# A change to a kernel

A Trainium2 kernel in raw Bass. Each change is traced through the code before it is run; then its result is given, and at the end why.

## The inputs

From the reference program:

~~~python
kernel_name = 'mk_adaln_d1_jaxref_r8_4765b1'
~~~

The reference program's inputs, by name, type and shape:

~~~text
L0_attn_hidden_states: float32 [8, 256, 256]
L0_attn_Wq: float32 [256, 32, 64]
L0_attn_bq: float32 [32, 64]
L0_attn_Wk: float32 [256, 8, 64]
L0_attn_bk: float32 [8, 64]
L0_attn_Wv: float32 [256, 8, 64]
L0_attn_bv: float32 [8, 64]
L0_attn_Wo: float32 [32, 64, 256]
L0_attn_bo: float32 [256]
L0_attn_sinks: float32 [32]
L0_ffn_gate_w: float32 [256, 64]
L0_ffn_bias: float32 [64]
L0_ffn_w_gate: float32 [64, 256, 96]
L0_ffn_w_up: float32 [64, 256, 96]
L0_ffn_w_down: float32 [64, 96, 256]
L0_ffn_ws_gate: float32 [256, 96]
L0_ffn_ws_up: float32 [256, 96]
L0_ffn_ws_down: float32 [96, 256]
L0_c: float32 [8, 256]
L0_wmod: float32 [256, 1536]
~~~

## The kernel

This version passes the check below. Parts that the changes do not touch are left out, as marked.

~~~python
from contextlib import ExitStack
import numpy as np
import concourse.bass as bass
from concourse import mybir
F32, F32R, BF16, U32, I32 = (mybir.dt.float32, mybir.dt.float32r, mybir.dt.bfloat16,
                             mybir.dt.uint32, mybir.dt.int32)
ALU = mybir.AluOpType
ACT = mybir.ActivationFunctionType
AX = mybir.AxisListType
P = 128
B, S, M = 8, 256, 256
H, HKV, D = 32, 8, 64
R = H // HKV
NT = S // P
# ... lines 15 to 21 left out
E, K, F = 64, 6, 96
G, KG = 8, 4
CAP = 2 * (2 * 128 * K // E)
# ... lines 25 to 90 left out
def build(nc, t):
# ... lines 92 to 94 left out
    with ExitStack() as ctx:
# ... lines 96 to 100 left out
        slot_weight = sb("slot_weight", [P, B * NT, K])
# ... lines 102 to 105 left out
        with ExitStack() as c:
            def sa(name, shape, dt=F32):
                return sb(name, shape, dt, c)
            k = dict(
                x=x, ident=ident, slot_index=slot_index, slot_weight=slot_weight,
# ... lines 111 to 128 left out
        experts(nc, t, w, x, ident, slot_index, slot_weight, xbuf, ybuf, mod_dram)
# ... lines 130 to 136 left out
def setup(nc, t, k, late, zero, xbuf, mod_dram):
    with ExitStack() as c:
        def sb(name, shape, dt=F32):
            return c.enter_context(nc.sbuf_tensor(name, shape, dt))
        def sem(name):
            return c.enter_context(nc.semaphore(name))
# ... lines 143 to 160 left out
        small_in, x_in, mod_in = (sem(n) for n in ("small_in", "x_in", "mod_in"))
        w_in = [sem(f"w_in{g}") for g in range(HKV)]
        const_in, zeroed = sem("const_in"), sem("zeroed")
        cond_exp, cond_step, cond_turned, cond_copied = (sem(n) for n in ("cond_exp", "cond_step", "cond_turned", "cond_copied"))
        mod_done, mod_step, mod_out, hi_done, lo_done = (sem(n) for n in ("mod_done", "mod_step", "mod_out", "hi_done", "lo_done"))
        stat_step, std_done, eps_set, neg_done, idr_done = (sem(n) for n in ("stat_step", "std_done", "eps_set", "neg_done", "idr_done"))
# ... lines 167 to 218 left out
        def _(dve):
            link_count = [0]
            def link(ins):
                link_count[0] += 1
                ins.then_inc(cond_step, 1)
# ... lines 224 to 228 left out
            link(nc.vector.tensor_tensor(cond_s[:], cond_e[:], cond[:], ALU.mult))
# ... lines 230 to 244 left out
            nc.vector.tensor_scalar(sign[:], gates, 0.0, 2.0, ALU.is_ge, ALU.mult).then_inc(mod_step, 1)
            nc.vector.scalar_tensor_tensor(size[:], gates, -1.0, gates, ALU.mult, ALU.max).then_inc(mod_step, 1)
# ... lines 247 to 250 left out
            nc.vector.tensor_tensor(gates, size[:], sign[:], ALU.mult).then_inc(mod_step, 2)
# ... lines 252 to 255 left out
            link(nc.vector.tensor_tensor(nwt[:], rstd[:], rstd[:], ALU.mult))
            link(nc.vector.tensor_scalar_add(std[:], mv[:, :, 1], EPS))
            link(nc.vector.tensor_tensor(nwt[:], nwt[:], std[:], ALU.mult))
            link(nc.vector.tensor_scalar(nwt[:], nwt[:], -0.5, 1.5, ALU.mult, ALU.add))
            link(nc.vector.tensor_tensor(rstd[:], rstd[:], nwt[:], ALU.mult))
            link(nc.vector.scalar_tensor_tensor(nmr[:], mv[:, :, 0], -1.0, rstd[:], ALU.mult, ALU.mult))
# ... lines 262 to 285 left out
def attention(nc, t, k, w, late, xbuf, mod_dram):
    x, ident = k["x"], k["ident"]
    tickets = Tickets()
    with ExitStack() as c:
# ... lines 290 to 293 left out
        def sem(name):
            return c.enter_context(nc.semaphore(name))
# ... lines 296 to 349 left out
        match = sb("match", [P, K, E])
        kmiss = sb("kmiss", [P, NT, 8])
        scatter_index = sb("scatter_index", [P, NT, 8], U32)
        has_slot = sb("has_slot", [P, NT, K], BF16)
        any_slot = sb("any_slot", [1, NT, K])
# ... lines 355 to 361 left out
        mod_a_in, mod_b_in, gate_a_in = sem("mod_a_in"), sem("mod_b_in"), sem("gate_a_in")
        preset, h_scaled, h_mult, h_ready, ht_hi_done, ht_ready = (
            sem(n) for n in ("preset", "h_scaled", "h_mult", "h_ready", "ht_hi_done", "ht_ready"))
        proj_done, proj_read, v_read, sin_done, cos_done, roped, qk_hi_done, qk_lo_done, key_again_done = (
            sem(n) for n in ("proj_done", "proj_read", "v_read", "sin_done", "cos_done", "roped", "qk_hi_done", "qk_lo_done", "key_again_done"))
        filled = [sem(f"filled{i}") for i in range(2)]
        drained = [sem(f"drained{i}") for i in range(2)]
        scores_done, row_max_done, neg_max_done, sink_arg_done, probs_done, sink_exp_done = (
            sem(n) for n in ("scores_done", "row_max_done", "neg_max_done", "sink_arg_done", "probs_done", "sink_exp_done"))
        pv_done, denom_done, heads_done, op_done = (sem(n) for n in ("pv_done", "denom_done", "heads_done", "op_done"))
        attn_read, attn_gated, x1_done, norm_step, seed_done, h2_scaled, h2_mult, h2_done = (
            sem(n) for n in ("attn_read", "attn_gated", "x1_done", "norm_step", "seed_done", "h2_scaled", "h2_mult", "h2_done"))
        sg_exp, rs_copied, sg_step, hs_step, shared_gated, x_done = (
            sem(n) for n in ("sg_exp", "rs_copied", "sg_step", "hs_step", "shared_gated", "x_done"))
        route_step, sel_done, pos_copied, scattered, index_done = (
            sem(n) for n in ("route_step", "sel_done", "pos_copied", "scattered", "index_done"))
        slots_flagged, scatters_counted = sem("slots_flagged"), sem("scatters_counted")
# ... lines 379 to 407 left out
        def norm2_modulate(eng, b):
            eng.wait_ge(h2_scaled, 2 * b + 2)
            eng.wait_ge(mod_b_in, 16 * (b + 1))
            eng.tensor_tensor(h2[:], h2[:], mod_b[:, 1:2].to_broadcast((P, NT, M)), ALU.mult).then_inc(h2_mult, 1)
            eng.wait_ge(h2_mult, b + 1)
            eng.tensor_tensor(h2[:], h2[:], mod_b[:, 0:1].to_broadcast((P, NT, M)), ALU.add).then_inc(h2_done, 1)
        @block.sync
        def _(sp):
            def load_a(b):
                sp.dma_start(mod_a[:], mod_dram[bass.ds(b, 1), 0:2].to_broadcast((P, 2, M))).then_inc(mod_a_in, 16)
            def load_gate(b):
                sp.dma_start(gate_a[:], mod_dram[bass.ds(b, 1), 2:3].to_broadcast((P, 1, M))).then_inc(gate_a_in, 16)
            def load_b(b):
                sp.dma_start(mod_b[:], mod_dram[bass.ds(b, 1), 3:6].to_broadcast((P, 3, M))).then_inc(mod_b_in, 16)
# ... lines 422 to 442 left out
        def _(pool):
            def norm_modulate(b):
# ... lines 445 to 449 left out
                nc.gpsimd.tensor_tensor(h_norm[:], h_norm[:], mod_a[:, 1:2].to_broadcast((P, NT, M)), ALU.mult)\
                    .then_inc(h_mult, 1)
                pool.wait_ge(h_mult, b + 1)
                nc.gpsimd.tensor_tensor(h_norm[:], h_norm[:], mod_a[:, 0:1].to_broadcast((P, NT, M)), ALU.add)\
                    .then_inc(h_ready, 2)
            def rope_cos(n, i):
# ... lines 456 to 458 left out
                nc.gpsimd.tensor_tensor(rope_a[:, i].rearrange("p (h d) -> p h d", d=D),
                                        qk_raw[:, i].rearrange("p (h d) -> p h d", d=D),
                                        k["cos"][:, i:i + 1].to_broadcast((P, R + 1, D)), ALU.mult).then_inc(cos_done, 1)
            def rope_add(n, i):
                pool.wait_ge(cos_done, 2 * n + i + 1)
                pool.wait_ge(sin_done, 2 * n + i + 1)
                nc.gpsimd.tensor_tensor(rope_a[:, i], rope_a[:, i], rope_b[:, i], ALU.add).then_inc(roped, 1)
# ... lines 466 to 470 left out
            def residual(b):
                pool.wait_ge(attn_read, b + 1)
                pool.wait_ge(gate_a_in, 16 * (b + 1))
                nc.gpsimd.tensor_tensor(attn[:], attn[:], gate_a[:].to_broadcast((P, NT, M)), ALU.mult)\
                    .then_inc(attn_gated, 1)
                wait_apart(pool, attn_gated, b + 1)
                xb = x[:, bass.ds(b * NT, NT)]
                nc.gpsimd.tensor_tensor(xb, xb, attn[:], ALU.add).then_inc(x1_done, 1)
            def shared_act(b):
                pool.wait_ge(sg_step, 3 * b + 3)
                pool.wait_ge(rs_copied, b + 1)
                nc.gpsimd.tensor_tensor(hs[:], sg[:, :, E:], rs[:, :, E:E + F], ALU.mult).then_inc(hs_step, 1)
                pool.wait_ge(hs_step, 2 * b + 1)
                nc.gpsimd.tensor_tensor(hs[:], hs[:], rs[:, :, E + F:], ALU.mult).then_inc(hs_step, 1)
            def add_shared(b):
                wait_apart(pool, shared_gated, b + 1)
                xb = x[:, bass.ds(b * NT, NT)]
                nc.gpsimd.tensor_tensor(xb, xb, shared[:], ALU.add).then_inc(x_done, 1)
            def scatter_rows(i, j):
                nc.gpsimd.indirect_dma_start(
                    xbuf, bass.IndirectOffsetOnAxis(ap=scatter_index[:, i, j:j + 1], axis=0),
# ... lines 492 to 498 left out
            pairs = [(i, j) for i in range(NT) for j in range(K)]
# ... lines 500 to 533 left out
            def end():
                shared_act(B - 1)
                pool.wait_ge(scatters_counted, 3)
                counts = [pool.value_load(n_scatters[0:1, i:i + 1], min_val=0, max_val=K) for i in range(NT)]
                for i, j in pairs:
                    with pool.If(counts[i] > j):
                        scatter_rows(i, j)
                add_shared(B - 1)
                pool.wait_ge(scattered, 16 * (NT * K * (B - 1) + counts[0] + counts[1]))
            rounds(pool, step, start, end)
        @block.scalar
        def _(act):
# ... lines 546 to 548 left out
            def norm_scale(b):
                if not isinstance(b, int) or b > 0:
                    act.wait_ge(ht_ready, b)
                for i in range(NT):
                    nc.scalar.activation(h_norm[:, i], x[:, bass.ds(b * NT + i, 1)], ACT.Identity,
                                         bias=k["nmr"][:, bass.ds(b * NT + i, 1)],
                                         scale=k["rstd"][:, bass.ds(b * NT + i, 1)]).then_inc(h_scaled, 1)
# ... lines 556 to 569 left out
            def positions_out(section, b, fb):
# ... lines 571 to 576 left out
                act.sem_inc(drained[bank], 1)
# ... lines 578 to 585 left out
            def norm2_scale(b):
                act.wait_ge(norm_step, NORM_STEPS * (b + 1))
                if not isinstance(b, int) or b > 0:
                    act.wait_ge(scattered, 16 * NT * K * b)
                for i in range(NT):
                    nc.scalar.activation(h2[:, i], x[:, bass.ds(b * NT + i, 1)], ACT.Identity,
# ... lines 592 to 656 left out
        def _(dve):
# ... lines 658 to 660 left out
            def ht_low(section, name, b, nb):
# ... lines 662 to 666 left out
                dve.sem_inc(drained[bank], 1)
            def add_bias(n, g, quad, i):
# ... lines 669 to 671 left out
                nc.vector.tensor_tensor(qk_raw[:, i], pj[:, 0:RW], k["bias"][:, g, 0:RW], ALU.add)\
                    .then_inc(proj_read, 1)
                nc.vector.tensor_tensor(v[:, quad, i, 0:D], pj[:, RW:GW], k["bias"][:, g, RW:GW], ALU.add)\
                    .then_inc(v_read, 1)
            def rope_sin(n, i):
# ... lines 677 to 682 left out
                nc.vector.tensor_tensor(b2, q2, sn, ALU.mult).then_inc(sin_done, 1)
# ... lines 684 to 687 left out
            def negate_maxima(n, g, par, i):
                dve.wait_ge(row_max_done, 2 * (2 * n + i) + 2)
                nc.vector.scalar_tensor_tensor(neg_max[:, par, i], row_max[:, par, i], -1.0,
                                               k["neg_sink"][:, g], ALU.mult, ALU.min).then_inc(neg_max_done, 1)
            def sink_exponents(n, g, par):
                dve.wait_ge(neg_max_done, 2 * n + 2)
                nc.vector.tensor_tensor(sink_arg[:, par], neg_max[:, par],
                                        k["sink"][:, g:g + 1].to_broadcast((P, NT, R)), ALU.add)\
                    .then_inc(sink_arg_done, 1)
            def normalise(n, par, i):
# ... lines 698 to 701 left out
                nc.vector.tensor_tensor(d, full[:, :, D:D + 1], sink_exp[:, par, i].unsqueeze(2), ALU.add)\
# ... lines 703 to 706 left out
                nc.vector.tensor_tensor(heads[:, par, i].rearrange("p (h d) -> p h d", d=D), full[:, :, 0:D],
                                        d.to_broadcast((P, R, D)), ALU.mult).then_inc(heads_done, 1)
            def attention_out(b):
# ... lines 710 to 714 left out
                nc.vector.tensor_tensor(attn[:], op[:], k["bo"][:].unsqueeze(1).to_broadcast((P, NT, M)), ALU.add)\
                    .then_inc(attn_read, 1)
            class Chain:
                def __init__(self, semaphore, total):
                    self.semaphore, self.total, self.done = semaphore, total, 0
                def __call__(self, fb, *instructions):
                    for ins in instructions:
                        ins.then_inc(self.semaphore, 1)
# ... lines 723 to 728 left out
            def norm2_stats(b):
# ... lines 730 to 732 left out
                norm(b, *[nc.vector.bn_stats(st2[:, i], x[:, bass.ds(b * NT + i, 1)]) for i in two])
                norm(b, *[nc.vector.bn_aggr(mv2[:, i], st2[:, i]) for i in two])
            def norm2_guess(b):
# ... lines 736 to 738 left out
                norm(b, nc.vector.tensor_scalar(y2[:].bitcast(I32), z2[:].bitcast(I32), -1.0, float(SEED),
                                                ALU.mult, ALU.add))
            def norm2_newton(b):
                norm(b, nc.vector.tensor_tensor(z2[:], y2[:], y2[:], ALU.mult))
                norm(b, nc.vector.scalar_tensor_tensor(z2[:], z2[:], -0.5, var2[:], ALU.mult, ALU.mult))
                norm(b, nc.vector.scalar_tensor_tensor(y2[:], z2[:], 1.5, y2[:], ALU.add, ALU.mult))
            def norm2_shift(b):
                norm(b, nc.vector.scalar_tensor_tensor(nmr2[:], mv2[:, :, 0], -1.0, y2[:], ALU.mult, ALU.mult))
# ... lines 747 to 754 left out
            def release_rs(section, b, fb):
                bank, _, _ = tickets.use(section, "RS", b)
                dve.wait_ge(rs_copied, fb + 1)
                dve.sem_inc(drained[bank], 1)
# ... lines 759 to 761 left out
            def route_bests(fb):
                pick(fb, nc.vector.tensor_tensor(sbias[:], sg[:, :, 0:E], k["r_bias"][:].unsqueeze(1).to_broadcast((P, NT, E)), ALU.add))
                pick(fb, *[nc.vector.max(top2[:, i, g], sbias[:, i, g * 8:g * 8 + 8]) for i in two for g in range(G)])
            def route_groups(fb):
                pick(fb, nc.vector.tensor_tensor(gscore[:, :, 0:G], top2[:, :, :, 0], top2[:, :, :, 1], ALU.add))
# ... lines 767 to 769 left out
            def route_candidates(fb):
                pick(fb, nc.vector.tensor_tensor(gmask[:], grep[:, :, 0:G], gscore[:, :, 0:G], ALU.not_equal))
                pick(fb, nc.vector.tensor_scalar(gneg[:], gmask[:], -1.0, BIG, ALU.add, ALU.mult),
                     nc.vector.tensor_tensor(each(cand), each(sbias), gmask[:].unsqueeze(3).to_broadcast(full), ALU.mult))
                pick(fb, nc.vector.tensor_tensor(each(cand), each(cand), gneg[:].unsqueeze(3).to_broadcast(full), ALU.add))
            def route_experts(fb):
                pick(fb, *[nc.vector.max(etop[:, i], cand[:, i]) for i in two])
                pick(fb, nc.vector.memset(etop[:, :, K:], -BIG))
                pick(fb, *[nc.vector.match_replace(erep[:, i], etop[:, i], cand[:, i], -2.0 * BIG) for i in two])
                pick(fb, nc.vector.tensor_tensor(erep[:], erep[:], cand[:], ALU.not_equal))
                pick(fb, nc.vector.tensor_tensor(each(sel), each(erep), gmask[:].unsqueeze(3).to_broadcast(full), ALU.mult))
                dve.sem_inc(sel_done, 1)
            def route_weights(fb):
                pick(fb, nc.vector.tensor_tensor(weight[:], sg[:, :, 0:E], sel[:], ALU.mult))
                pick(fb, nc.vector.tensor_reduce(wsum[:], weight[:], AX.X, ALU.add))
                pick(fb, nc.vector.reciprocal(wsum[:], wsum[:]))
                pick(fb, nc.vector.scalar_tensor_tensor(weight[:], weight[:], ROUTE_SCALE,
                                                        wsum[:].unsqueeze(2).to_broadcast((P, NT, E)), ALU.mult, ALU.mult))
            def route_slots(fb):
                dve.wait_ge(pos_copied, fb + 1)
                pick(fb, nc.vector.scalar_tensor_tensor(valid[:], pos[:], float(CAP), sel[:], ALU.is_lt, ALU.mult),
                     nc.vector.tensor_tensor(key[:], pos[:], k["slot_base"][:].unsqueeze(1).to_broadcast((P, NT, E)), ALU.add),
                     nc.vector.tensor_tensor(taken[:], taken[:], sel[:, 0], ALU.add))
                pick(fb, nc.vector.tensor_tensor(key[:], key[:], valid[:], ALU.mult),
                     nc.vector.tensor_tensor(weight[:], weight[:], valid[:], ALU.mult),
                     nc.vector.tensor_tensor(taken[:], taken[:], sel[:, 1], ALU.add))
                pick(fb, *[nc.vector.max(ktop[:, i], key[:, i]) for i in two])
            def route_index(fb):
                if not isinstance(fb, int) or fb > 0:
                    dve.wait_ge(scattered, 16 * NT * K * fb)
                pick(fb, nc.vector.tensor_scalar(kmiss[:], ktop[:], 0.0, 1.0e6, ALU.is_equal, ALU.mult))
                pick(fb, nc.vector.scalar_tensor_tensor(kmiss[:], ktop[:], -1.0, kmiss[:], ALU.add, ALU.add))
                pick(fb, nc.vector.tensor_copy(scatter_index[:], kmiss[:]),
                     nc.vector.tensor_copy(k["slot_index"][:, bass.ds(fb * NT, NT)], kmiss[:]))
                dve.sem_inc(index_done, 1)
            def count_scatters():
                nc.vector.tensor_scalar(has_slot[:], kmiss[:, :, 0:K], float(SLOTS), None, ALU.is_lt).then_inc(slots_flagged, 1)
                bank = await_full(dve, "end", "COUNT", 0)
                nc.vector.tensor_scalar(any_slot[:], tb[bank][0:1, 0:NT * K].rearrange("o (i k) -> o i k", i=NT), 0.0, None,
                                        ALU.is_gt).then_inc(scatters_counted, 1)
                dve.wait_ge(scatters_counted, 1)
                dve.sem_inc(drained[bank], 1)
                nc.vector.tensor_reduce(counts_f[:], any_slot[:], AX.X, ALU.add).then_inc(scatters_counted, 1)
                dve.wait_ge(scatters_counted, 2)
                nc.vector.tensor_copy(n_scatters[:], counts_f[:]).then_inc(scatters_counted, 1)
            def route_match(fb, i):
                wide = (P, K, E)
                pick(fb, nc.vector.tensor_tensor(match[:], key[:, i:i + 1].to_broadcast(wide),
                                                 ktop[:, i, 0:K].unsqueeze(2).to_broadcast(wide), ALU.is_equal))
                pick(fb, nc.vector.tensor_tensor(match[:], match[:], weight[:, i:i + 1].to_broadcast(wide), ALU.mult))
                pick(fb, nc.vector.tensor_reduce(k["slot_weight"][:, bass.ds(fb * NT + i, 1)], match[:].unsqueeze(1),
                                                 AX.X, ALU.add))
            def shared_out(section, b, fb):
# ... lines 823 to 825 left out
                nc.vector.tensor_tensor(shared[:], tb[bank][:, :].rearrange("p (i m) -> p i m", i=NT),
                                        mod_b[:, 2:3].to_broadcast((P, NT, M)), ALU.mult).then_inc(shared_gated, 1)
                dve.wait_ge(shared_gated, fb + 1)
                dve.sem_inc(drained[bank], 1)
# ... lines 830 to 931 left out
        def _(pe):
# ... lines 933 to 1126 left out
                pe.wait_ge(preset, 1)
                turn_norm("start", "H", 0, 0)
                for n in range(2):
                    for i in range(NT):
                        project(0, n, n, i)
                for i in range(NT):
                    turn_q("start", f"Q{i}", 0, 0, 0, i)
                turn_k("start", "KT", 0, 0, 0)
                for name in ("Q1", "KT"):
                    await_drained(pe, "start", name, 0)
            def end():
                turn_norm2("end", 0, B - 1)
                router("end", 0)
                turn_shared("end", 0, B - 1)
                shared_down("end", 0)
                positions("end", 0, B - 1)
                pe.wait_ge(slots_flagged, 1)
                bank = claim("end", "COUNT", 0)
                nc.tensor.matmul(tb[bank][0:1, 0:NT * K], k["ones_b"][:, 0:1], has_slot[:].rearrange("p i k -> p (i k)"),
                                 start=True, stop=True).then_inc(filled[bank], 1)
            rounds(pe, step, start, end)
NORM_STEPS = 2 * NT + 3 + 3 * 3 + 1
ROUTE_STEPS = (1 + NT * G) + (1 + NT + 1 + NT) + (1 + 2 + 1) + (NT + 1 + NT + 1 + 1) + 4 \
    + (3 + 3 + NT) + (1 + 1 + 2) + 3 * NT
CHUNK = 4
CS = CHUNK * CAP
RING = 4
NCHUNK = E // CHUNK
HALF = CS // 2
PAIR_ROWS = P // 2
def expert_weights(nc, ctx, base, end):
    w = dict(gate_up=[], down=[],
             gate_up_in=[ctx.enter_context(nc.semaphore(f"gate_up_in{i}")) for i in range(RING)],
             down_in=[ctx.enter_context(nc.semaphore(f"down_in{i}")) for i in range(RING)])
    at = base
    for r in range(RING):
        w["gate_up"].append(nc.alloc_sbuf_tensor_at(f"w_gate_up{r}", [P, 2, CHUNK, KM * F], F32, offset=at))
        at += 2 * CHUNK * KM * F * 4
        w["down"].append(nc.alloc_sbuf_tensor_at(f"w_down{r}", [F, CHUNK, M], F32, offset=at))
        at += CHUNK * M * 4
    assert at <= end
    return w
def load_gate_up(sp, t, w, a, r):
    e = bass.ds(a * CHUNK, CHUNK)
    for u, name in enumerate(("w_gate", "w_up")):
        sp.dma_start(w["gate_up"][r][:, u], t[name].rearrange("e (p k) f -> p e (k f)", k=KM)[:, e])\
            .then_inc(w["gate_up_in"][r], 16)
def load_down(sp, t, w, a, r):
    sp.dma_start(w["down"][r][:], t["w_down"].rearrange("e f m -> f e m")[:, bass.ds(a * CHUNK, CHUNK)])\
        .then_inc(w["down_in"][r], 16)
def experts(nc, t, w, x, ident, slot_index, slot_weight, xbuf, ybuf, mod_dram):
    with ExitStack() as c:
        def sb(name, shape, dt=F32):
            return c.enter_context(nc.sbuf_tensor(name, shape, dt))
        def sem(name):
            return c.enter_context(nc.semaphore(name))
        rows = sb("rows", [HALF, RING, 2, M])
        rows_t = sb("rows_t", [P, 2, KM, CS + PAIR_ROWS - CAP])
        ex = sb("ex", [P, 2, CHUNK // 2, F])
        hid = sb("hid", [P, 2, CHUNK // 2, F])
        hid_t = sb("hid_t", [F, 2, CHUNK // 2, P])
        out_rows = sb("out_rows", [P, 2, CHUNK // 2, M])
        has_slot = sb("all_has_slot", [P, B * NT, K], BF16)
        ones = sb("ones", [P, 1], BF16)
        any_slot = sb("all_any_slot", [1, B * NT, K])
        n_gathers = sb("n_gathers", [1, B * NT])
        n_gathers_i = sb("n_gathers_i", [1, B * NT], I32)
        arrived = sb("arrived", [1, B // 2, 2])
        n_arrivals = sb("n_arrivals", [1, B // 2, 2], I32)
        gathered = sb("gathered", [P, 2, NT, K, M])
        index = sb("index", [P, 2, NT, 8], U32)
        wts = sb("wts", [P, 2, NT, K])
        total = sb("total", [P, 2, NT, M])
        gate = sb("gate", [P, B, M])
        result = sb("result", [P, 2, NT, M])
        pt, pg, ph, pd = ([c.enter_context(nc.psum_tensor(f"{n}{i}", [P, 512], F32)) for i in range(2)]
                          for n in ("pt", "pg", "ph", "pd"))
        rows_in = [sem(f"rows_in{i}") for i in range(RING)]
        turned, turned_out, hidden_done, exp_done, act_step, hid_done, hid_turned, hid_t_done, down_done = (
            sem(n) for n in ("turned", "turned_out", "hidden_done", "exp_done", "act_step", "hid_done", "hid_turned",
# ... lines 1207 to 1214 stand in the diff
        x_rows = xbuf.rearrange("(a h s) m -> s a h m", h=2, s=HALF)
        def chunks(eng, step):
            for r in range(RING):
                step(r, r)
            with eng.Fori(1, NCHUNK // RING - 1) as i:
                for r in range(RING):
                    step(i * RING + r, r)
            for r in range(RING):
                step(NCHUNK - RING + r, r)
        def exists(a):
            return not isinstance(a, int) or a < NCHUNK
        def is_first(a, n):
            return isinstance(a, int) and a < n
        @block.sync
        def _(sp):
            def load_rows(a, r):
                sp.dma_start(rows[:, r], x_rows[:, bass.ds(a, 1)]).then_inc(rows_in[r], 16)
            def refill(a, r):
                if exists(a + RING):
                    sp.wait_ge(turned, a + 1)
                    load_rows(a + RING, r)
                    sp.wait_ge(hidden_done, a + 1)
                    load_gate_up(sp, t, w, a + RING, r)
                if not is_first(a, 2) and exists(a - 2 + RING):
                    sp.wait_ge(down_done, a - 1)
                    load_down(sp, t, w, a - 2 + RING, (r - 2) % RING)
            for r in range(RING):
                load_rows(r, r)
            sp.dma_start(gate[:], mod_dram[:, 5].unsqueeze(0).to_broadcast((P, B, M))).then_inc(gate_in, 16)
            chunks(sp, refill)
            out = t["out"].rearrange("(t p) m -> p t m", p=P)
            with sp.Fori(0, B // 2) as i:
                for par in range(2):
                    b = i * 2 + par
                    sp.wait_ge(result_done, b + 1)
                    sp.dma_start(out[:, bass.ds(b * NT, NT)], result[:, par]).then_inc(written[par], 16)
            for par in range(2):
                sp.wait_ge(written[par], 16 * B // 2)
        @block.tensor
        def _(pe):
            pe.wait_ge(flagged, 2)
            nc.tensor.matmul(pd[1][0:1, 0:B * NT * K], ones[:], has_slot[:].rearrange("p n k -> p (n k)"),
                             start=True, stop=True).then_inc(counted, 1)
            def loads(a, r):
                return a // RING + 1 if isinstance(a, int) else (a - r) // RING + 1
            def turn_rows(a, r):
                pe.wait_ge(rows_in[r], 16 * loads(a, r))
                if not is_first(a, 2):
                    pe.wait_ge(turned_out, a - 1)
                for m in range(KM):
                    for h in range(2):
                        src = rows[:, r, h].rearrange("s (p k) -> s k p", k=KM)[:, m]
                        last = nc.tensor.transpose(pt[r % 2][:, m * CS + h * HALF:m * CS + (h + 1) * HALF],
                                                   src, ident[0:HALF, 0:HALF])
                last.then_inc(turned, 1)
            def gate_up(a, r):
                par = r % 2
                pe.wait_ge(w["gate_up_in"][r], 32 * loads(a, r))
                pe.wait_ge(turned_out, a + 1)
                if is_first(a, 1):
                    pe.wait_ge(padded, 1)
                if not is_first(a, 2):
                    pe.wait_ge(hid_done, a - 1)
                for pair in range(CHUNK // 2):
                    for m in range(KM):
                        for q in range(2):
                            e = 2 * pair + q
                            last = nc.tensor.matmul(
                                pg[par][q * PAIR_ROWS:(q + 1) * PAIR_ROWS, pair * 2 * F:(pair + 1) * 2 * F]
                                .rearrange("s (u f) -> s u f", u=2),
                                rows_t[:, par, m, e * CAP:e * CAP + PAIR_ROWS],
                                w["gate_up"][r][:, :, e, m * F:(m + 1) * F],
                                start=(m == 0), stop=(m == KM - 1))
                last.then_inc(hidden_done, 1)
            def turn_hidden(a, r):
                par = r % 2
                pe.wait_ge(hid_done, a + 1)
                if not is_first(a, 2):
                    pe.wait_ge(hid_t_done, a - 1)
                for pair in range(CHUNK // 2):
# ... lines 1295 to 1327 left out
        def _(act):
# ... lines 1329 to 1331 left out
                    act.wait_ge(hidden_done, a - 1)
                nc.scalar.activation(rows_t[:, r % 2, :, 0:CS],
                                     pt[r % 2][:, 0:KM * CS].rearrange("p (k s) -> p k s", k=KM), ACT.Copy).then_inc(turned_out, 1)
            def exp_gate(a, r):
                act.wait_ge(hidden_done, a + 1)
                if not is_first(a, 2):
                    act.wait_ge(hid_done, a - 1)
                gates = pg[r % 2][:, 0:CHUNK * F].rearrange("s (p u f) -> s p u f", u=2, f=F)[:, :, 0]
                nc.scalar.activation(ex[:, r % 2], gates, ACT.Exp, scale=-1.0).then_inc(exp_done, 1)
            def hidden_out(a, r):
                act.wait_ge(hid_turned, a + 1)
                if not is_first(a, 2):
                    act.wait_ge(down_done, a - 1)
                nc.scalar.activation(hid_t[:, r % 2].rearrange("f p s -> f (p s)"), ph[r % 2][0:F, 0:CHUNK // 2 * P],
                                     ACT.Copy).then_inc(hid_t_done, 1)
            def out(a, r):
                par = r % 2
                act.wait_ge(down_done, a + 1)
                if not is_first(a, 2):
                    act.wait_ge(stored[par], stores_before(a, r))
                nc.scalar.activation(out_rows[:, par].rearrange("s p m -> s (p m)"), pd[par][:], ACT.Copy)\
                    .then_inc(out_done, 1)
                act.wait_ge(out_done, a + 1)
                pairs = bass.ds(a * (CHUNK // 2), CHUNK // 2)
                for q in range(2):
                    act.dma_start(y_rows[q, :, pairs], out_rows[q * PAIR_ROWS:q * PAIR_ROWS + CAP, par])\
                        .then_inc(stored[par], 16)
            def step(a, r):
                if exists(a + 2):
                    exp_gate(a + 2, (r + 2) % RING)
                if exists(a + 3):
                    rows_out(a + 3, (r + 3) % RING)
                if exists(a + 1):
                    hidden_out(a + 1, (r + 1) % RING)
                out(a, r)
            for a in range(3):
                rows_out(a, a)
                if a < 2:
                    exp_gate(a, a)
            hidden_out(0, 0)
            chunks(act, step)
        @block.vector
        def _(dve):
            nc.vector.memset(rows_t[:, :, :, CS:], 0.0).then_inc(padded, 1)
            nc.vector.memset(ones[:], 1.0).then_inc(flagged, 1)
            nc.vector.tensor_scalar(has_slot[:], slot_index[:, :, 0:K], float(SLOTS), None, ALU.is_lt).then_inc(flagged, 1)
            dve.wait_ge(counted, 1)
            nc.vector.tensor_scalar(any_slot[:].rearrange("o n k -> o (n k)"), pd[1][0:1, 0:B * NT * K], 0.0, None,
                                    ALU.is_gt).then_inc(count_step, 1)
            dve.wait_ge(count_step, 1)
            nc.vector.tensor_reduce(n_gathers[:], any_slot[:], AX.X, ALU.add).then_inc(count_step, 1)
            dve.wait_ge(count_step, 2)
            nc.vector.tensor_scalar_max(n_gathers[:, 0:2 * NT], n_gathers[:, 0:2 * NT], 1.0).then_inc(count_step, 1)
            dve.wait_ge(count_step, 3)
            nc.vector.tensor_copy(n_gathers_i[:], n_gathers[:]).then_inc(count_step, 1)
            nc.vector.tensor_reduce(arrived[:].rearrange("o i p -> o (i p)"),
                                    n_gathers[:].rearrange("o (b n) -> o b n", n=NT), AX.X, ALU.add).then_inc(count_step, 1)
            for i in range(1, B // 2):
                dve.wait_ge(count_step, 4 + i)
                nc.vector.tensor_tensor(arrived[:, i], arrived[:, i], arrived[:, i - 1], ALU.add).then_inc(count_step, 1)
            dve.wait_ge(count_step, 4 + B // 2)
            nc.vector.tensor_scalar_mul(n_arrivals[:], arrived[:], 16.0).then_inc(count_step, 1)
            dve.wait_ge(count_step, 5 + B // 2)
            def hidden(a, r):
                par = r % 2
                dve.wait_ge(exp_done, a + 1)
                nc.vector.tensor_scalar_add(ex[:, par], ex[:, par], 1.0).then_inc(act_step, 1)
                dve.wait_ge(act_step, 3 * a + 1)
                nc.vector.reciprocal(ex[:, par], ex[:, par]).then_inc(act_step, 1)
                dve.wait_ge(act_step, 3 * a + 2)
                both = pg[par][:, 0:CHUNK * F].rearrange("s (p u f) -> s p u f", u=2, f=F)
                nc.vector.tensor_tensor(ex[:, par], ex[:, par], both[:, :, 0], ALU.mult).then_inc(act_step, 1)
                dve.wait_ge(act_step, 3 * a + 3)
                if not is_first(a, 2):
                    dve.wait_ge(hid_turned, a - 1)
                nc.vector.tensor_tensor(hid[:, par], ex[:, par], both[:, :, 1], ALU.mult).then_inc(hid_done, 1)
            def step(a, r):
                if exists(a + 2):
                    hidden(a + 2, (r + 2) % RING)
            hidden(0, 0)
# ... lines 1412 to 1437 stand in the diff
                    .then_inc(result_done, 1)
            for par in range(2):
                combine(par, par, 0)
            with dve.Fori(1, B // 2) as i:
                for par in range(2):
                    combine(i * 2 + par, par, i)
        @block.gpsimd
        def _(pool):
            nc.gpsimd.memset(gathered[:], 0.0).then_inc(cleared, 1)
            pool.wait_ge(cleared, 1)
            pool.wait_ge(count_step, 4)
            for par in range(2):
                pool.wait_ge(stored[par], 32 * NCHUNK // 2)
            def gather_rows(par, n, j):
                nc.gpsimd.indirect_dma_start(
                    gathered[:, par, n, j], None, ybuf,
                    bass.IndirectOffsetOnAxis(ap=index[:, par, n, j:j + 1], axis=0),
                    bounds_check=SLOTS - 1, oob_is_err=False).then_inc(gathered_in[par], 16)
            def gather(b, par, i):
                if not isinstance(i, int):
                    pool.wait_ge(summed[par], i)
                nc.gpsimd.tensor_copy(index[:, par], slot_index[:, bass.ds(b * NT, NT)]).then_inc(picked, 1)
                wait_alone(pool, picked, b + 1, cleared)
                for n in range(NT):
                    count = pool.value_load(n_gathers_i[0:1, bass.ds(b * NT + n, 1)], min_val=0, max_val=K)
                    if isinstance(i, int):
                        gather_rows(par, n, 0)
                    for j in range(1 if isinstance(i, int) else 0, K):
                        with pool.If(count > j):
                            gather_rows(par, n, j)
            for par in range(2):
                gather(par, par, 0)
            with pool.Fori(1, B // 2) as i:
                for par in range(2):
                    gather(i * 2 + par, par, i)
def constants():
    half = D // 2
    inv = (1.0 / np.float32(150000.0) ** (np.arange(half, dtype=np.float32) * 2.0 / D)).astype(np.float32)
    angle = np.arange(S, dtype=np.float32)[:, None] * inv[None, :]
    scale = np.float32(D ** -0.25)
    cos, sin = np.cos(angle) * scale, np.sin(angle) * scale
    tiles = lambda a: np.ascontiguousarray(a.reshape(NT, P, D).transpose(1, 0, 2)).astype(np.float32)
    i, j = np.arange(P)[:, None], np.arange(P)[None, :]
    mask = np.stack([np.where(P + j - i > WINDOW, NEG, 0.0), np.where(P + i - j > WINDOW, NEG, 0.0)], 1)
    return {
        "cos": tiles(np.concatenate([cos, cos], 1)), "sin": tiles(np.concatenate([-sin, sin], 1)),
        "ident": np.eye(P, dtype=np.float32), "tri": (i < j).astype(np.float32), "mask": mask.astype(np.float32),
        "slot_base": (np.arange(E) * CAP + 1).astype(np.float32)[None, :],
    }
def kernel(**inputs):
    import concourse.bacc as bacc
    from concourse.bass_utils import run_bass_kernel_spmd
    a = {n: np.asarray(v) for n, v in inputs.items()}
    turn = lambda w: np.concatenate([w[..., 0::2], w[..., 1::2]], -1)
    wq = turn(a["L0_attn_Wq"]).reshape(M, HKV, QW)
    wk, wv = turn(a["L0_attn_Wk"]), a["L0_attn_Wv"]
    bq = turn(a["L0_attn_bq"]).reshape(HKV, QW)
    bk, bv = turn(a["L0_attn_bk"]), a["L0_attn_bv"]
    arrays = {
        "x": a["L0_attn_hidden_states"].reshape(B * S, M),
        "wqkv": np.concatenate([wq, wk, wv], -1).transpose(1, 0, 2),
        "bias": np.concatenate([bq, bk, bv], -1).reshape(1, HKV * GW),
        "wo": a["L0_attn_Wo"].reshape(H * D, M), "bo": a["L0_attn_bo"].reshape(1, M),
        "sinks": a["L0_attn_sinks"].reshape(1, H),
        "w_router": np.concatenate([a["L0_ffn_gate_w"], a["L0_ffn_ws_gate"], a["L0_ffn_ws_up"]], -1),
        "ws_down": a["L0_ffn_ws_down"], "r_bias": a["L0_ffn_bias"].reshape(1, E),
        "w_gate": a["L0_ffn_w_gate"], "w_up": a["L0_ffn_w_up"], "w_down": a["L0_ffn_w_down"],
        "c": a["L0_c"], "wmod": a["L0_wmod"],
        **constants(),
    }
    nc = bacc.Bacc("TRN2", target_bir_lowering=False, num_devices=1)
    feed, t = {}, {}
    for name, value in arrays.items():
        value = np.ascontiguousarray(value)
        feed[f"in_{name}"] = value
        t[name] = nc.dram_tensor(f"in_{name}", value.shape, mybir.dt.from_np(value.dtype), kind="ExternalInput").ap()
    t["out"] = nc.dram_tensor("out", [B * S, M], F32, kind="ExternalOutput").ap()
    build(nc, t)
    got = run_bass_kernel_spmd(nc, [feed], core_ids=[0])
    return got.results[0]["out"].reshape(B, S, M)
~~~

## The check

Each version is built for the chip and then run in the instruction-level simulator with its race detector on. The run must end, and the outputs must be finite and agree with the reference within bounds. A version can fail by a data race, a semaphore race, a deadlock, NaN or inf, wrong values, a read of memory that it has not written, or a refusal by the build. The simulator fills memory that was never written with NaN and refuses most reads of bytes that still belong to an earlier tile.

## Change 1, to the kernel above

~~~diff
--- before.py
+++ after.py
@@ -1207,8 +1207,9 @@
                              "hid_t_done", "down_done"))
         out_done, padded, stored = sem("out_done"), sem("padded"), [sem(f"stored{i}") for i in range(2)]
         flagged, counted, count_step = sem("flagged"), sem("counted"), sem("count_step")
-        gate_in, cleared, picked, sum_step, result_done = (
-            sem(n) for n in ("gate_in", "cleared", "picked", "sum_step", "result_done"))
+        gate_in, cleared, picked, wts_done, gated, result_done = (
+            sem(n) for n in ("gate_in", "cleared", "picked", "wts_done", "gated", "result_done"))
+        sum_step = [sem(f"sum_step{n}") for n in range(NT)]
         gathered_in, written, summed = ([sem(f"{n}{i}") for i in range(2)] for n in ("gathered_in", "written", "summed"))
         block = c.enter_context(nc.Block())
         y_rows = ybuf.rearrange("(e two s) m -> two s e m", two=2, s=CAP)
@@ -1412,26 +1413,29 @@
             hidden(1, 1)
             chunks(dve, step)
             dve.wait_ge(gate_in, 16)
-            STEPS = 1 + NT * K + 1
             def combine(b, par, i):
-                nc.vector.tensor_copy(wts[:, par], slot_weight[:, bass.ds(b * NT, NT)]).then_inc(sum_step, 1)
-                dve.wait_ge(sum_step, STEPS * b + 1)
+                counts = [dve.value_load(n_gathers_i[0:1, bass.ds(b * NT + n, 1)], min_val=0, max_val=K) for n in range(NT)]
+                nc.vector.tensor_copy(wts[:, par], slot_weight[:, bass.ds(b * NT, NT)]).then_inc(wts_done, 1)
+                dve.wait_ge(wts_done, b + 1)
                 arrivals = dve.value_load(n_arrivals[0:1, bass.ds(i, 1), par], min_val=16, max_val=16 * NT * K * B)
                 dve.wait_ge(gathered_in[par], arrivals)
                 for j in range(K):
                     for n in range(NT):
                         out, g, wt = total[:, par, n], gathered[:, par, n, j], wts[:, par, n, j:j + 1]
                         if j == 0:
-                            ins = nc.vector.tensor_scalar(out, g, wt, None, ALU.mult)
-                        else:
-                            dve.wait_ge(sum_step, STEPS * b + 1 + NT * (j - 1) + n + 1)
-                            ins = nc.vector.scalar_tensor_tensor(out, g, wt, out, ALU.mult, ALU.add)
-                        ins.then_inc(sum_step, 1)
-                dve.wait_ge(sum_step, STEPS * b + 1 + NT * K)
+                            nc.vector.tensor_scalar(out, g, wt, None, ALU.mult).then_inc(sum_step[n], 1)
+                            continue
+                        with dve.If(counts[n] > j):
+                            dve.wait_ge(sum_step[n], K * b + j)
+                            nc.vector.scalar_tensor_tensor(out, g, wt, out, ALU.mult, ALU.add).then_inc(sum_step[n], 1)
+                        with dve.Else():
+                            dve.sem_inc(sum_step[n], 1)
+                for n in range(NT):
+                    dve.wait_ge(sum_step[n], K * (b + 1))
                 dve.sem_inc(summed[par], 1)
                 nc.vector.tensor_tensor(total[:, par], total[:, par], gate[:, bass.ds(b, 1)].to_broadcast((P, NT, M)),
-                                        ALU.mult).then_inc(sum_step, 1)
-                dve.wait_ge(sum_step, STEPS * (b + 1))
+                                        ALU.mult).then_inc(gated, 1)
+                dve.wait_ge(gated, b + 1)
                 if not isinstance(i, int):
                     dve.wait_ge(written[par], 16 * i)
                 nc.vector.tensor_tensor(result[:, par], total[:, par], x[:, bass.ds(b * NT, NT)], ALU.add)\
~~~

### Trace

1. The diff, hunk by hunk.
   - Hunk 1: the single `sum_step` becomes a list of NT = 2 semaphores, and `wts_done` and `gated` are added.
   - Hunk 2a: `STEPS` goes, and `combine` gains two `value_load`s of `n_gathers_i` into `counts`.
   - Hunk 2b: the `wts` copy increments `wts_done`.
   - Hunk 2c: j = 0 increments `sum_step[n]`. For j > 0 an If on `counts[n] > j` runs the multiply-add, and its Else does `sem_inc`.
   - Hunk 2d: the final waits are `K * (b + 1)` per n, and the gate multiply goes to `gated`.

2. Names and space. The semaphore count grows from 1 to 4 here, so by 3. Those of `attention` and `setup` are entered on their own ExitStacks, and the printed part of `experts` opens a few dozen against the 256 of a NeuronCore. No buffer grows. Every printed use of the old `sum_step` and `STEPS` lies in `combine` and is replaced. Lines 1295 to 1327 are left out and cannot be checked.

3. Who writes `n_gathers_i` before the Vector queue loads it? The increments of `count_step` are any_slot 1, reduce 2, max 3, copy to `n_gathers_i` and reduce to `arrived` 4 and 5, three prefix adds 6 to 8, `n_arrivals` 9. The Vector queue does `dve.wait_ge(count_step, 5 + B // 2)` = 9 before `hidden(0, 0)`. Nine is the full total, so the int copy has completed. Nothing rewrites the tile later. Index b * NT + n runs 0 to 15 in a [1, 16] tile, and the sum of K = 6 flags lies in 0..6, inside min_val and max_val.

4. Does a skipped j lose a contribution? `n_gathers` sums, over j, whether any partition has `slot_index[:, :, j] < SLOTS`. For "count > j" to be exact, the used columns must be a prefix. `ktop` comes from `nc.vector.max` on `key`, in descending order, and `key` is multiplied by `valid`, so per row the positive keys come first and the zeros after. `kmiss` turns a zero key into about 1e6 - 1, which is above SLOTS. Each row is a prefix, and so is the union over rows.
   - For a column past the prefix, `match` is true where key equals 0, and it is multiplied by `weight`, which was multiplied by the same `valid`. The weight is 0 there.
   - The omitted term is 0 times a finite value, since `gathered` starts from `memset(gathered[:], 0.0)` and later holds gathered rows. The sum stays the same.
   - The clamp `tensor_scalar_max(..., 1.0)` on the first four tiles lifts a count of 0 to 1, which touches no j > 0.

5. Count 0 in a later tile: j = 0 still runs, and it is the plain write of `total`, so `total` never carries an old batch. It reads stale but finite `gathered` rows with weight 0, as the arithmetic in step 4 allows.

6. Semaphore values with a full count, b = 0, n = 0. The j = 0 op takes it to 1. At j = 1, `wait_ge(sum_step[0], 0 + 1)` passes and the op takes it to 2, and so on until j = 5 waits 5 and brings 6. The final wait is 6. For b = 3 the base is 18: j = 1 waits 19, j = 5 waits 23, the final wait is 24. For b = 7 the base is 42 and the final wait is 48. Each combine adds K per n on either branch, so no deadlock by value.

7. Mixed branches: can an early `sem_inc` satisfy a wait that guards data? The Trainium skill says a sequencer-only increment may fire while the earlier engine instruction is still in flight. Take b = 1, counts[0] = 3. Values: base 6, j = 0 op to 7, j = 1 waits 7, j = 2 waits 8. At j = 3, 4, 5 Else adds 3 at once, perhaps before the j = 2 op lands. The value may be 11 with the op outstanding.
   - The next wait on `sum_step[0]` is the final 12, which needs all six increments, the op's among them. No partial value is awaited after an Else, because `counts[n] > j` with a fixed count never turns true again as j rises.
   - With a count of 0 or 1, five sequencer increments may precede the j = 0 op's one; again only the total is awaited.

8. Could n = 0's Else pass n = 1's guard? With one shared semaphore it would. Here `sum_step[n]` is separate: with counts 1 and 6, tile 1's waits are met only by tile 1's own ops. Each intermediate wait in the If branch equals the number of all increments issued so far on that semaphore, so it is exact.

9. Crossing b. The increments of b + 1 follow `for n in range(NT): dve.wait_ge(sum_step[n], K * (b + 1))`, so no increment of the next trip mixes with a wait of this one. `wts_done` and `gated` get one increment per b and are waited at b + 1, which closes likewise.

10. Reads of `gathered` against the next gather. `summed[par]` is incremented after both final waits, so every read of `gathered[:, par]` has completed. Pool's `wait_ge(summed[par], i)` stands before its index copy and gathers. Arrivals are unchanged: all DMAs of b land before j = 0.

11. Same-engine hazards without the shared count. The gate multiply reads both halves of `total`; both final waits cover all writers. The `result` add waits `gated` at b + 1. `total[par]` is rewritten at b + 2, after b + 1's `gated` wait, and that later in-order op shows the `result` add of b done. `wts[par]` is rewritten at b + 2, when all its readers have been waited. Removing the wait before j on a skipped trip leaves no reader unguarded.

12. Operands. The Vector op is the same `scalar_tensor_tensor` with all operands in SBUF at partition 0, so no quadrant mismatch arises. The loads, the If and the dynamic `wait_ge` all appear elsewhere in the code, on Pool or Vector. The Else form on an engine appears in no printed line, and neither does a register expression `K * b + j` first lowered inside a branch. The final wait on `K * (b + 1)` lies outside the branches. How the builder shares such values is not shown, which leaves a residual doubt rather than a fault.

13. Weighing. No fault is found. The riskiest new access is the gate multiply reading `total` after Else increments that may overtake the last multiply-add; `dve.wait_ge(sum_step[n], K * (b + 1))` closes it by demanding the full total. The remaining risks are the Else construct and a race checker that dislikes sequencer and engine increments on one semaphore. The forecast is that the version passes.

Verdict before the run: it passes the check (chance of passing: 77 in 100).

### Result

The version passed the check.

## Why change 1 passed

A near version failed with a data race:

~~~text
RaceCondition: Single-core race (core 0)
READ(total) without proper synchronization with prior op WRITE(total) which is DVE instruction #2104, but this READ is only synchronized with DVE instructions through #2103.
[cut]
~~~

From that version to this one (the hunks that bear on the fault; one other is left out):

~~~diff
--- before.py
+++ after.py
@@ -1208,6 +1208,7 @@
         out_done, padded, stored = sem("out_done"), sem("padded"), [sem(f"stored{i}") for i in range(2)]
         flagged, counted, count_step = sem("flagged"), sem("counted"), sem("count_step")
-        gate_in, cleared, picked, sum_step, result_done = (
-            sem(n) for n in ("gate_in", "cleared", "picked", "sum_step", "result_done"))
+        gate_in, cleared, picked, wts_done, gated, result_done = (
+            sem(n) for n in ("gate_in", "cleared", "picked", "wts_done", "gated", "result_done"))
+        sum_step = [sem(f"sum_step{n}") for n in range(NT)]
         gathered_in, written, summed = ([sem(f"{n}{i}") for i in range(2)] for n in ("gathered_in", "written", "summed"))
         block = c.enter_context(nc.Block())
@@ -1424,16 +1424,17 @@
                         out, g, wt = total[:, par, n], gathered[:, par, n, j], wts[:, par, n, j:j + 1]
                         if j == 0:
-                            nc.vector.tensor_scalar(out, g, wt, None, ALU.mult).then_inc(sum_step, 1)
+                            nc.vector.tensor_scalar(out, g, wt, None, ALU.mult).then_inc(sum_step[n], 1)
                             continue
                         with dve.If(counts[n] > j):
-                            dve.wait_ge(sum_step, STEPS * b + 1 + NT * (j - 1) + n + 1)
-                            nc.vector.scalar_tensor_tensor(out, g, wt, out, ALU.mult, ALU.add).then_inc(sum_step, 1)
+                            dve.wait_ge(sum_step[n], K * b + j)
+                            nc.vector.scalar_tensor_tensor(out, g, wt, out, ALU.mult, ALU.add).then_inc(sum_step[n], 1)
                         with dve.Else():
-                            dve.sem_inc(sum_step, 1)
-                dve.wait_ge(sum_step, STEPS * b + 1 + NT * K)
+                            dve.sem_inc(sum_step[n], 1)
+                for n in range(NT):
+                    dve.wait_ge(sum_step[n], K * (b + 1))
                 dve.sem_inc(summed[par], 1)
                 nc.vector.tensor_tensor(total[:, par], total[:, par], gate[:, bass.ds(b, 1)].to_broadcast((P, NT, M)),
-                                        ALU.mult).then_inc(sum_step, 1)
-                dve.wait_ge(sum_step, STEPS * (b + 1))
+                                        ALU.mult).then_inc(gated, 1)
+                dve.wait_ge(gated, b + 1)
                 if not isinstance(i, int):
                     dve.wait_ge(written[par], 16 * i)
~~~

The weak place is `dve.sem_inc(sum_step[n], 1)` in the Else: the sequencer performs it without waiting for an earlier Vector operation to complete (skill page: sequencer-only increments are no completion signal). A tile's branch takes `counts[n] > j`, and the count is fixed, so once one Else runs, every later j of that tile runs Else too. Each `dve.wait_ge(sum_step[n], K * b + j)` therefore sees only j operation increments of that trip and needs all of them. The final `K * (b + 1)` needs all six, from both branches.

In the near version both tiles shared `sum_step`. Recounted for trip b with base 14b, tile 0 with count 1 and tile 1 with a larger one: the `wts` copy, tile 0's multiply and tile 0's Else at j = 1 already give 3. Tile 1's wait at j = 1 is `STEPS * b + 1 + NT * (j - 1) + n + 1`, also 3 above the base. It can pass while tile 1's own j = 0 write is in flight. The message fits: a read of `total` synchronised only through #2103 while the write is #2104. Which j this was is not named; this pair is likely. Separate semaphores remove the foreign increments.

On a chip. No chip run of this version is shown, and a pass in the simulator leaves that open.

The trace in hindsight. Steps 7 and 8 decided it: step 7 shows that no partial value is awaited after an Else, and step 8 that another tile's Else cannot meet a tile's guard, which is the near version's failure. Recounting bears out 9 for `count_step`, waits 19, 23 and 24 at b = 3, 48 at the end, and 11 against 12 in step 7. 

The result settles the doubts of steps 12 and 13: the build takes Else and `K * b + j` inside a branch, and the race detector accepts mixed increments here. Step 2 leaves lines 1295 to 1327 unchecked; nothing turned on them.

To carry over. When a skipped operation is replaced by a sequencer increment on the same semaphore, check for each later wait whether that increment can stand in for an operation still in flight, above all one of another tile whose branch may differ.
